# Two-layer edge-conditioned graph attention with hyperbolic edge scoring

A Trainium2 kernel in raw Bass, and a series of changes to it. Each change is traced through the code, then its result is given.

The kernel sorts the edges with four radix passes while it builds the first gather table. It then runs two attention layers, each with a pass per edge direction and a node update, then hyperbolic node and edge stages, and ends with a pass over the nodes. SP moves data between DRAM and SBUF, Pool gathers and scatters, PE transposes and multiplies into PSUM, ACT copies and applies functions, and DVE does scans and elementwise work. Nodes go in 20 chunks of 20 columns and attention edges in 50 groups of 4, with two slots each; `steps` and `pipelined` peel the first iterations and loop over the rest. All order between engines comes from hand-written semaphores, which `upto` offsets by run so that one set serves several layers. In `pe_node`, banks 2 to 4 and 5 to 7 take two matmul outputs, and the free halves of banks 4 and 7 take the next layer's scores.

## The inputs

The reference program's inputs, by name, type and shape:

~~~text
x: float32 [50000, 64]
src: int32 [25000]
dst: int32 [25000]
edge_weight: float32 [25000]
edge_weight1: float32 [25000, 1]
node_vec1: float32 [50000, 1]
L0_gnn_gat_W: float32 [2, 4, 64, 128]
L0_gnn_gat_asrc: float32 [2, 4, 2, 64]
L0_gnn_gat_adst: float32 [2, 4, 2, 64]
L0_gnn_gat_bias: float32 [2, 4, 128]
L0_gnn_mlp_W1: float32 [2, 576, 64]
L0_gnn_mlp_b1: float32 [2, 64]
L0_gnn_mlp_W2: float32 [2, 64, 64]
L0_gnn_mlp_b2: float32 [2, 64]
L0_gnn_ln_g: float32 [2, 64]
L0_gnn_ln_b: float32 [2, 64]
L1_gnn_lin_W: float32 [64, 64]
L1_gnn_bias: float32 [1, 64]
L1_gnn_att_W1: float32 [64, 130]
L1_gnn_att_b1: float32 [64]
L1_gnn_att_W2: float32 [1, 64]
L1_gnn_att_b2: float32 [1]
L1_gnn_ln_g: float32 [64]
L1_gnn_ln_b: float32 [64]
~~~

## The kernel

This version passes the check below. Parts that the changes do not touch are left out, as marked.

~~~python
import concourse.bass as bass
from concourse import mybir
from concourse.alu_op_type import AluOpType as ALU
from contextlib import ExitStack
N, E, D = 50000, 25000, 64
P = 125
TN, TE = N // P, E // P
L, R, H = 2, 4, 2
NCHUNK = 20
CE, CN = TE // NCHUNK, TN // NCHUNK
NTAB = TN // CE
ROW = D + 16
HROW = 2 * D + 1
RADIX = 256
BIG = 1e30
MAXNORM = 1.0 - 0.004
MIN_NORM = 1e-15
CLIP = 1.0 - 1e-7
GRP = 4
NGRP = TE // GRP
GROUPS = CN // GRP
REC = 5
SKIP = 1000000
def build(nc, a, out):
    fp32, i32 = mybir.dt.float32, mybir.dt.int32
    ACT = mybir.ActivationFunctionType
    X = mybir.AxisListType.X
    ctx = ExitStack()
    with ctx:
        def sb(name, shape, dt=fp32):
            return ctx.enter_context(nc.sbuf_tensor(name, shape, dt))
        def sem(name):
            return ctx.enter_context(nc.semaphore(name))
        def dram(name, shape):
            return nc.dram_tensor(name, shape, fp32, kind="Internal").ap()
# ... lines 36 to 44 left out
        def by_part(t):
            return t.rearrange("(p t) w -> p (t w)", p=P)
        def chunk(t, c, width, cols):
            return by_part(t)[:, bass.ds(c * (cols * width), cols * width)]
        arena = sb("arena", [128, 2 * TE * ROW])
        def area(at, cols, width):
            return arena[0:P, at:at + cols * width].rearrange("p (t w) -> p t w", w=width)
        G = [area(d * TE * ROW, TE, ROW) for d in range(2)]
        nodes = area(0, TN, D)
        edges_v = area(0, TE, D)
        SPARE = TN * D
        pool_a = sb("pool_a", [128, 2 * CE * HROW])
        pool_b = sb("pool_b", [128, 2 * CE * HROW])
        def slot_of(pool, s, cols, width):
            return pool[0:P, s * CE * HROW:s * CE * HROW + cols * width].rearrange("p (t w) -> p t w", w=width)
        scratch = sb("scratch", [128, 12 * TN])
# ... lines 61 to 118 left out
        def raw(parts, n):
            raw_at[0] += n
            return arena[0:parts, raw_at[0] - n:raw_at[0]]
# ... lines 122 to 132 left out
        ps = ctx.enter_context(nc.psum_tensor("ps", [128, 8 * 512], fp32))
        def bank(b, n=1):
            return ps[:, b * 512:(b + n) * 512]
        spacer = {k: sem(f"s_spacer_{k}") for k in ("sp", "act", "pool", "pe", "dve")}
        def hold(eng, who, s, value):
            if isinstance(value, int):
                if value > 0:
                    eng.wait_ge(s, value)
            else:
                eng.wait_ge(s, value)
                eng.sem_inc(spacer[who], 1)
        def steps(eng, n, body, at=0):
            if at == 0:
                for s in range(2):
                    body(0, s, s)
                at = 2
            with eng.Fori(at // 2, n // 2) as it:
                for s in range(2):
                    body(it, s, it * 2 + s)
        def pipelined(eng, n, depth, body, head=0):
            head = head or depth + depth % 2
            def peel(c):
                body(c // 2, c % 2, c, lambda k: 0 <= c - k < n)
            for c in range(head):
                peel(c)
            with eng.Fori(head // 2, n // 2) as it:
                for s in range(2):
                    body(it, s, it * 2 + s, lambda k: True)
            for c in range(n, n + depth):
                peel(c)
        def groups_by(c, s, lags, upto=-1):
            if isinstance(c, int):
                v = sum(GROUPS * min(max(c - k, 0), NCHUNK) for k in lags)
                v += sum(GROUPS for k in lags if k <= upto and 0 <= c - k < NCHUNK)
                return v, v % 2
            more = sum(1 for k in lags if k <= upto) - sum(lags)
            return c * (GROUPS * len(lags)) + GROUPS * more, (GROUPS * (len(lags) * s + more)) % 2
        class Signals(dict):
            run, per_run = 0, {}
            def upto(self, key, value):
                return self.run * self.per_run[key] + value if self.run else value
        def sems(name, names, slotted=()):
            made = Signals({k: sem(f"s_{name}_{k}") for k in names})
            made.update({k: [sem(f"s_{name}_{k}{s}") for s in range(2)] for k in slotted})
            return made
        def runs(made, n, per_run):
            out_ = []
            for k in range(n):
                ph = Signals(made)
                ph.run, ph.per_run = k, per_run
                out_.append(ph)
            return out_
        s_w = sem("s_weights_loaded")
        s_in = sem("s_edges_loaded")
        s_const = sem("s_constants")
        s_zeroed = sem("s_tables_zeroed")
        WP = sems("wprep", ("dve", "t", "tc", "mm", "act", "row"))
        TAB = sems("tab", ("tr", "trc", "mm", "rows"), ("load", "store"))
        SORT = runs(sems("sort", ("rec", "hist", "base", "staged"), ("scattered",)), 4,
                    dict(rec=16, hist=1, base=1, staged=NCHUNK, scattered=16 * TE // 2))
        ORD = runs(sems("order", ("diag", "bc", "done")), 2, dict(diag=1, bc=1, done=1))
        EDGE = runs(sems("edge", ("idx", "rows", "pair", "copied"), ("gathered", "permuted")), L,
                    dict(idx=3 * NCHUNK, rows=NCHUNK, pair=16 * NCHUNK, copied=NCHUNK, gathered=16 * TE, permuted=16 * TE // 2))
        att_runs = runs(sems("att", ("diag", "bc", "dve", "exp", "sums", "copied", "tr", "trc", "mm", "prod", "scan", "cv", "cvc", "carried", "stage"),
                             ("scattered",)), 2 * L,
                        dict(diag=3, bc=2, dve=1, exp=2, sums=1, copied=NGRP, tr=NGRP, trc=NGRP, mm=NGRP, prod=NGRP, scan=1, cv=1, cvc=1,
                             carried=1, stage=2 * NCHUNK, scattered=16 * TE // 2))
        ATT = [att_runs[2 * l:2 * l + 2] for l in range(L)]
        NODE = runs(sems("node", ("tr", "trc", "mm", "u", "th", "z", "zc", "sq", "var", "rstd", "h", "rows"), ("corr", "hin", "store")), L,
                    dict(tr=3 * GROUPS * NCHUNK, trc=3 * GROUPS * NCHUNK, mm=3 * GROUPS * NCHUNK, u=NCHUNK, th=NCHUNK, z=NCHUNK,
                         zc=NCHUNK, sq=NCHUNK, var=NCHUNK, rstd=NCHUNK, h=NCHUNK, rows=NCHUNK,
                         corr=16 * NCHUNK, hin=16 * NCHUNK // 2, store=16 * NCHUNK // 2))
        HYP = sems("hyp", ("act_asked", "pool_asked", "act", "pool", "used", "r0", "sq", "x0", "y", "point", "psq", "copied", "pq", "tr", "trc", "mm", "x1", "rows"), ("load", "store", "store2"))
        HE = sems("hedge", ("idx", "rows", "v", "sq", "act_asked", "pool_asked", "act", "pool", "pre", "gate", "scan", "cv", "cvc", "carried", "stage"), ("gathered", "scattered"))
        FIN = sems("fin", ("act_asked", "pool_asked", "act", "pool", "used1", "used2", "used3", "x", "sq", "sq0", "relu", "rows"), ("load1", "load2", "load3", "store"))
        s_link = sem("s_dve_link")
        block = ctx.enter_context(nc.Block())
        NCONST = 10
        SCORE_TILES = ((0, 16, 4 * 512 + 256), (16, CN, 7 * 512 + 256))
        NODE_LAGS = [(0, 1, 3), (0, 1)]
        V, A, T, GP = nc.vector, nc.scalar, nc.tensor, nc.gpsimd
        def cols(v, width=D):
            return v.unsqueeze(2).broadcast_to([P, v.shape[1], width])
        def rows_of(r, n):
            return r[0:P, :].unsqueeze(1).broadcast_to([P, n, D])
        def flat(v):
            return v.rearrange("p t w -> p (t w)")
        def chunk3(t, c, width, ncols):
            return chunk(t, c, width, ncols).rearrange("p (t w) -> p t w", w=width)
        def nchunk(c):
            return nodes[:, bass.ds(c * CN, CN), :]
        tab_rows = [area(s * CN * ROW, CN, ROW) for s in range(2)]
        n_h = [area((2 + s) * CN * ROW, CN, ROW) for s in range(2)]
        n_f, n_r, n_u, n_z, n_q = ([area(4 * CN * ROW + (2 * k + s) * CN * D, CN, D) for s in range(2)] for k in range(5))
        sp_a = [area(SPARE + s * CN * D, CN, D) for s in range(2)]
        sp_b = [area(SPARE + (2 + s) * CN * D, CN, D) for s in range(2)]
        sp_t = area(SPARE + 4 * CN * D, CN, D)
# ... lines 230 to 241 left out
        perm = g_src
        trv = [tr[:, s, :] for s in range(2)]
        weight_loads = []
        def bc(v, n=128):
            return v.rearrange("(a n) -> a n", a=1).broadcast_to([n, v.shape[0]])
# ... lines 247 to 266 left out
        NW = 16 * len(weight_loads)
        def sp_load_inputs(sp):
            for dst, name in ((dst_i[1][0:P, :], "dst"), (src_i[1][0:P, :], "src"), (off[0][0:P, 0, :], "edge_weight")):
                sp.dma_start(dst, a[name].rearrange("(p t) -> p t", p=P)).then_inc(s_in, 16)
            sp.dma_start(off[0][0:P, 1, :], a["edge_weight1"].rearrange("(p t) a -> p (t a)", p=P)).then_inc(s_in, 16)
            for dst, src in weight_loads:
                sp.dma_start(dst, src).then_inc(s_w, 16)
            sp.wait_ge(s_const, NCONST)
            for t in (corr_dram[0], corr_dram[1], agg_dram):
                with sp.Fori(0, NCHUNK) as c:
                    sp.dma_start(chunk(t, c, D, CN), zeros[0:P, :]).then_inc(s_zeroed, 16)
        def sp_table0(sp, at, n):
            def load(s, c):
                sp.dma_start(tab_rows[s][:, :, 0:D], chunk3(a["x"], c, D, CN)).then_inc(TAB["load"][s], 16)
            def store(s, c):
                hold(sp, "sp", TAB["rows"], c + 1)
                sp.dma_start(chunk(gat_table[0], c, ROW, CN), flat(tab_rows[s])).then_inc(TAB["store"][s], 16)
            if at == 0:
                for s in range(2):
                    load(s, s)
            with sp.Fori(at // 2, min(n, NCHUNK - 2) // 2) as it:
                for s in range(2):
                    store(s, it * 2 + s)
                    hold(sp, "sp", TAB["store"][s], it * 16 + 16)
                    load(s, it * 2 + s + 2)
            if n == NCHUNK:
                for s in range(2):
                    store(s, NCHUNK - 2 + s)
        def sp_sort(sp, k):
            for s in range(2):
                sp.wait_ge(SORT[k]["scattered"][s], SORT[k].upto("scattered", 16 * TE // 2))
            sp.dma_start(rec[0:P, :], by_part(rec_dram)).then_inc(SORT[k]["rec"], 16)
        def sp_pairs(sp, l):
            with sp.Fori(0, NCHUNK) as c:
                hold(sp, "sp", EDGE[l]["rows"], EDGE[l].upto("rows", c + 1))
                sp.dma_start(chunk(pair_dram, c, ROW, CE), flat(G[0][:, bass.ds(c * CE, CE), :])).then_inc(EDGE[l]["pair"], 16)
        def sp_node(sp, l):
            ph, table = NODE[l], gat_table[l]
            for d in range(2):
                for s in range(2):
                    sp.wait_ge(ATT[l][d]["scattered"][s], ATT[l][d].upto("scattered", 16 * TE // 2))
            def body(it, s, c, on):
                if on(0):
                    hold(sp, "sp", ph["u"], ph.upto("u", c - 1))
                    for d, to in enumerate((n_f, n_r)):
                        sp.dma_start(flat(to[s]), chunk(corr_dram[d], c, D, CN)).then_inc(ph["corr"][s], 16)
                    hold(sp, "sp", ph["z"], ph.upto("z", c - 1))
                    sp.dma_start(flat(n_h[s]), chunk(table, c, ROW, CN)).then_inc(ph["hin"][s], 16)
                if on(4):
                    hold(sp, "sp", ph["rows"], ph.upto("rows", c - 3))
                    if l + 1 < L:
                        sp.dma_start(chunk(gat_table[l + 1], c - 4, ROW, CN), flat(tab_rows[s])).then_inc(ph["store"][s], 16)
                    else:
                        sp.dma_start(chunk3(h2_dram, c - 4, D, CN), tab_rows[s][:, :, 0:D]).then_inc(ph["store"][s], 16)
            pipelined(sp, NCHUNK, 4, body)
            for s in range(2):
                sp.wait_ge(ph["store"][s], ph.upto("store", 16 * NCHUNK // 2))
        def sp_hyp(sp):
            ph = HYP
            def load(s, c):
                sp.dma_start(flat(sp_a[s]), chunk(h2_dram, c, D, CN)).then_inc(ph["load"][s], 16)
                sp.dma_start(flat(sp_b[s]), chunk(a["x"], c, D, CN)).then_inc(ph["load"][s], 16)
            for s in range(2):
                load(s, s)
            with sp.Fori(0, NCHUNK // 2 - 1) as it:
                for s in range(2):
                    hold(sp, "sp", ph["used"], ph.upto("used", it * 2 + s + 1))
                    load(s, it * 2 + s + 2)
            with sp.Fori(0, NCHUNK // 2) as it:
                for s in range(2):
                    hold(sp, "sp", ph["x0"], ph.upto("x0", it * 2 + s + 1))
                    sp.dma_start(chunk(x0_dram, it * 2 + s, D, CN), flat(sp_a[s])).then_inc(ph["store"][s], 16)
            with sp.Fori(0, NCHUNK // 2) as it:
                for s in range(2):
                    hold(sp, "sp", ph["rows"], ph.upto("rows", it * 2 + s + 1))
                    sp.dma_start(chunk(row_table, it * 2 + s, HROW, CN), flat(hyp_r[s])).then_inc(ph["store2"][s], 16)
                    sp.dma_start(chunk(col_table, it * 2 + s, HROW, CN), flat(hyp_c[s])).then_inc(ph["store2"][s], 16)
        def sp_final(sp):
            ph = FIN
            def pass_in(key, used, srcs):
                def load(s, c):
                    for to, t, w in srcs:
                        sp.dma_start(to[s], chunk3(t, c, w, CN)[:, :, 0:D]).then_inc(ph[key][s], 16)
                for s in range(2):
                    load(s, s)
                with sp.Fori(0, NCHUNK // 2 - 1) as it:
                    for s in range(2):
                        hold(sp, "sp", ph[used], it * 2 + s + 1)
                        load(s, it * 2 + s + 2)
            for s in range(2):
                sp.wait_ge(HE["scattered"][s], 16 * TE // 2)
# ... lines 358 to 363 left out
            with sp.Fori(0, NCHUNK // 2) as it:
                for s in range(2):
                    hold(sp, "sp", ph["rows"], ph.upto("rows", it * 2 + s + 1))
                    sp.dma_start(chunk(out, it * 2 + s, D, CN), flat(sp_b[s])).then_inc(ph["store"][s], 16)
            for s in range(2):
                sp.wait_ge(ph["store"][s], ph.upto("store", 16 * NCHUNK // 2))
        @block.sync
        def _(sp):
# ... lines 372 to 397 left out
        def pool_sort(gp, k, limit):
            if k:
                gp.wait_ge(SORT[k - 1]["rec"], SORT[k - 1].upto("rec", 16))
            def body(it, s, c):
                hold(gp, "pool", SORT[k]["staged"], SORT[k].upto("staged", c + 1))
                for j in range(CE):
                    gp.indirect_dma_start(rec_dram, bass.IndirectOffsetOnAxis(ap=place_i[0:P, s, j:j + 1], axis=0),
                                          rec_stage[0:P, s, j * REC:(j + 1) * REC], None,
                                          bounds_check=limit, oob_is_err=False).then_inc(SORT[k]["scattered"][s], 16)
            steps(gp, NCHUNK, body)
        def pool_gather(gp, dst, table, idx, limit, signal):
            gp.indirect_dma_start(dst, None, table, bass.IndirectOffsetOnAxis(ap=idx, axis=0),
                                  bounds_check=limit, oob_is_err=False).then_inc(signal, 16)
        def pool_edges(gp, l, limit, limit_e):
# ... lines 412 to 414 left out
            for s in range(2):
                gp.wait_ge(before["store"][s], before.upto("store", 16 * NCHUNK // 2))
            pool_ends(gp, ph, 0, (g_src, gat_table[l]), (g_dst, gat_table[l]), limit)
            gp.wait_ge(ORD[1]["done"], 2)
            gp.wait_ge(ph["pair"], ph.upto("pair", 16 * NCHUNK))
            def pairs(it, s, c, on):
# ... lines 421 to 426 left out
                if on(1):
                    hold(gp, "pool", ph["permuted"][1 - s], ph.upto("permuted", (it + s) * (16 * CE)))
                    GP.tensor_copy(G[1][:, bass.ds((c - 1) * CE, CE), :], perm[1 - s]).then_inc(ph["copied"], 1)
            pipelined(gp, NCHUNK, 1, pairs)
        def pool_ends(gp, ph, order, row_end, col_end, limit):
            def ends(it, s, c):
                hold(gp, "pool", ph["rows"], ph.upto("rows", c - 1))
                GP.tensor_copy(idx_a[0:P, s, :], src_i[order][0:P, bass.ds(c * CE, CE)]).then_inc(ph["idx"], 1)
                GP.tensor_copy(idx_b[0:P, s, :], dst_i[order][0:P, bass.ds(c * CE, CE)]).then_inc(ph["idx"], 1)
                hold(gp, "pool", ph["idx"], ph.upto("idx", c * 2 + 2))
                for j in range(CE):
                    pool_gather(gp, row_end[0][s][:, j, :], row_end[1], idx_a[0:P, s, j:j + 1], limit, ph["gathered"][s])
                    pool_gather(gp, col_end[0][s][:, j, :], col_end[1], idx_b[0:P, s, j:j + 1], limit, ph["gathered"][s])
            steps(gp, NCHUNK, ends)
# ... lines 441 to 451 left out
        def pool_node(gp, l):
            ph = NODE[l]
            def body(it, s, c):
                hold(gp, "pool", ph["var"], ph.upto("var", c + 1))
                GP.tensor_tensor(small[0:P, 4 + s, :], small[0:P, 2 + s, :], power[0:P, 1:2].broadcast_to([P, CN]), ALU.pow).then_inc(ph["rstd"], 1)
            steps(gp, NCHUNK, body)
        def pool_pow(gp, ph, n, out_, in_, which):
            gp.wait_ge(ph["pool_asked"], ph.upto("pool_asked", n + 1))
            GP.tensor_tensor(out_, in_, power[0:P, which:which + 1].broadcast_to([P, in_.shape[1]]), ALU.pow).then_inc(ph["pool"], 1)
        @block.gpsimd
        def _(gp):
# ... lines 463 to 472 left out
            pool_pow(gp, HYP, 0, bias_sc[0:P, 1:2], bias_sc[0:P, 0:1], 0)
            pool_pow(gp, HYP, 1, sc[3], sc[2], 1)
            pool_pow(gp, HYP, 2, sc[5], sc[4], 0)
            pool_pow(gp, HYP, 3, sc[4], sc[0], 0)
            pool_pow(gp, HYP, 4, sc[1], sc[11], 0)
            for s in range(2):
                gp.wait_ge(HYP["store2"][s], 32 * NCHUNK // 2)
            pool_ends(gp, HE, 1, (h_row, row_table), (h_col, col_table), limit)
            pool_pow(gp, HE, 0, sc[5][:, 0:TE], sc[3][:, 0:TE], 0)
# ... lines 482 to 488 left out
        def act_copy(dst, src):
            return A.activation(dst, src, ACT.Copy)
# ... lines 491 to 505 left out
        def act_groups(act, ph, base, parity, n):
            for j in range(n):
                b = (parity + j) % 2
                hold(act, "act", ph["mm"], ph.upto("mm", base + j - 1))
                hold(act, "act", ph["tr"], ph.upto("tr", base + j + 1))
                act_copy(trv[b][0:D, :], bank(b)[0:64, 0:GRP * P]).then_inc(ph["trc"], 1)
        def act_table0(act):
            def body(it, s, c):
                act_groups(act, TAB, c * GROUPS, s * GROUPS, GROUPS)
                hold(act, "act", TAB["mm"], (c + 1) * GROUPS)
                act_copy(tab_rows[s][:, :, D:ROW], bank(5)[0:P, 0:CN * 16].rearrange("p (t w) -> p t w", w=16)).then_inc(TAB["rows"], 1)
            steps(act, NCHUNK, body)
        def act_attention(act, l, d):
            ph = ATT[l][d]
            Es, Sf, F, B, mx, pp = att
            act.wait_ge(ph["dve"], ph.upto("dve", 1))
            A.activation(pp, F, ACT.Exp)
            A.activation(Sf, B, ACT.Exp).then_inc(ph["exp"], 1)
            act.wait_ge(ph["sums"], ph.upto("sums", 1))
            act_copy(carry4[0:P, 2:4, :], bank(7)[0:P, 0:8].rearrange("p (k s) -> p k s", k=2)).then_inc(ph["exp"], 1)
            def group(it, s, g, on):
                if on(0):
                    hold(act, "act", ph["tr"], ph.upto("tr", g - 1))
                    act_copy(grp_stage[0:P, s, :].rearrange("p (t w) -> p t w", w=D), G[d][:, bass.ds(g * GRP, GRP), 0:D]).then_inc(ph["copied"], 1)
                if on(1):
                    hold(act, "act", ph["mm"], ph.upto("mm", g - 2))
                    hold(act, "act", ph["tr"], ph.upto("tr", g))
                    act_copy(trv[1 - s][0:D, :], bank(1 - s)[0:64, 0:GRP * P]).then_inc(ph["trc"], 1)
            pipelined(act, NGRP, 1, group)
            act_carry(act, ph)
        def act_carry(act, ph):
            act.wait_ge(ph["cv"], ph.upto("cv", 1))
            act_copy(carry_v[0:P, :], bank(7)[0:P, 64:64 + D]).then_inc(ph["cvc"], 1)
        def act_node(act, l):
            ph, lags = NODE[l], NODE_LAGS[l]
            def copies(c, s, k):
                act_groups(act, ph, *groups_by(c, s, lags, k - 1), GROUPS)
            def body(it, s, c, on):
                if on(1):
                    hold(act, "act", ph["u"], ph.upto("u", c))
                    A.activation(n_u[1 - s], n_u[1 - s], ACT.Tanh).then_inc(ph["th"], 1)
                if on(2):
                    hold(act, "act", ph["zc"], ph.upto("zc", c - 1))
                    A.activation(n_q[s], n_z[s], ACT.Square).then_inc(ph["sq"], 1)
                if on(0):
                    copies(c, s, 0)
                if on(1):
                    copies(c, s, 1)
                if l + 1 < L and on(3):
                    copies(c, s, 3)
                    hold(act, "act", ph["mm"], ph.upto("mm", groups_by(c, s, lags, 3)[0]))
                    sc_ = tab_rows[1 - s][:, :, D:ROW]
                    for lo, hi, b in SCORE_TILES:
                        t = act_copy(sc_[:, lo:hi, :], ps[0:P, b:b + (hi - lo) * 16].rearrange("p (t w) -> p t w", w=16))
                    t.then_inc(ph["rows"], 1)
            pipelined(act, NCHUNK, 3 if l + 1 < L else 2, body)
        def act_square(act, ph, asked, told, value, out_, in_):
            hold(act, "act", ph[asked], value)
            A.activation(out_, in_, ACT.Square).then_inc(ph[told], 1)
        def act_square_in(act, it, s, c):
            hold(act, "act", FIN["load1"][s], it * 32 + 32)
            hold(act, "act", FIN["used1"], c - 1)
            A.activation(squares[s], sp_b[s], ACT.Square).then_inc(FIN["sq0"], 1)
        def act_logs(act, ph, n, c_, lp, lm):
            act.wait_ge(ph["act_asked"], ph.upto("act_asked", n + 1))
            A.activation(lp, c_, ACT.Ln, bias=1.0)
            A.activation(lm, c_, ACT.Ln, bias=1.0, scale=-1.0).then_inc(ph["act"], 1)
        def act_fn(act, ph, n, out_, in_, fn, **kw):
            act.wait_ge(ph["act_asked"], ph.upto("act_asked", n + 1))
            A.activation(out_, in_, fn, **kw).then_inc(ph["act"], 1)
        @block.scalar
        def _(act):
            act_weights(act)
            act_table0(act)
            for l in range(L):
                for d in range(2):
                    act_attention(act, l, d)
                act_node(act, l)
            act_fn(act, HYP, 0, bias_sc[0:P, 2:3], bias_sc[0:P, 1:2], ACT.Tanh)
            steps(act, NCHUNK, lambda it, s, c: act_square(act, HYP, "r0", "sq", c + 1, squares[s], nchunk(c)))
            act_logs(act, HYP, 1, sc[6], sc[7], sc[8])
            def linear(it, s, c, on):
                if on(0):
                    act_groups(act, HYP, c * GROUPS, s * GROUPS, GROUPS)
                if on(1):
                    hold(act, "act", HYP["mm"], c * GROUPS)
                    y = bank(2 + 3 * (1 - s), 3)[0:P, 0:CN * D].rearrange("p (t w) -> p t w", w=D)
                    act_copy(nchunk(c - 1), y)
                    A.activation(squares[1 - s], y, ACT.Square).then_inc(HYP["y"], 1)
            pipelined(act, NCHUNK, 1, linear)
            act_fn(act, HYP, 2, sc[6], sc[5], ACT.Tanh)
            steps(act, NCHUNK, lambda it, s, c: act_square(act, HYP, "point", "psq", c + 1, squares[s], nchunk(c)))
            act_logs(act, HYP, 3, sc[6], sc[7], sc[8])
            act.wait_ge(HYP["act_asked"], 5)
            def tables(it, s, c):
                hold(act, "act", HYP["store2"][s], it * 32)
                act_copy(hyp_r[s][:, :, 0:D], nchunk(c)).then_inc(HYP["x1"], 1)
                act_copy(hyp_c[s][:, :, 0:D], nchunk(c))
                for t in (hyp_r[s], hyp_c[s]):
                    last_ = act_copy(t[:, :, 2 * D], sc[11][:, bass.ds(c * CN, CN)])
                last_.then_inc(HYP["copied"], 1)
                act_groups(act, HYP, c * GROUPS + NCHUNK * GROUPS, s * GROUPS, GROUPS)
            steps(act, NCHUNK, tables)
            steps(act, NCHUNK, lambda it, s, c: act_square(act, HE, "v", "sq", c + 1, e_sq[s], edges_v[:, bass.ds(c * CE, CE), :]))
            act_logs(act, HE, 0, sc[6][:, 0:TE], sc[7][:, 0:TE], sc[8][:, 0:TE])
            def gate(it, s, c):
                hold(act, "act", HE["pre"], c + 1)
                A.activation(hyp_stage[s], edges_pre[:, bass.ds(c * CE, CE), :], ACT.Sigmoid).then_inc(HE["gate"], 1)
# ... lines 614 to 621 left out
            def relu(it, s, c):
                hold(act, "act", FIN["x"], c + 1 + 2 * NCHUNK)
                A.activation(squares[s], nchunk(c), ACT.Square)
                A.activation(nchunk(c), nchunk(c), ACT.Relu).then_inc(FIN["relu"], 1)
                hold(act, "act", FIN["relu"], c + 1)
                A.activation(products[s], nchunk(c), ACT.Square).then_inc(FIN["sq"], 1)
            steps(act, NCHUNK, relu)
            act_fn(act, FIN, 2, sc[4], sc[2], ACT.Tanh)
# ... lines 630 to 632 left out
        def mm(out_, w, x, start=True, stop=True):
            return T.matmul(out_, w, x, start=start, stop=stop)
# ... lines 635 to 664 left out
        def pe_transpose_group(pe, ph, b, value, tile):
            hold(pe, "pe", ph["trc"], ph.upto("trc", value - 1))
            for i in range(GRP):
                t = T.transpose(bank(b)[0:64, i * P:(i + 1) * P], tile(i), ident[0:P, 0:P])
            t.then_inc(ph["tr"], 1)
        def pe_groups(pe, ph, base, parity, n, tile, w, out_):
            def products(j):
                hold(pe, "pe", ph["trc"], ph.upto("trc", base + j + 1))
                b = (parity + j) % 2
                for i in range(GRP):
                    t = mm(out_(j * GRP + i), trv[b][0:w.shape[0], i * P:(i + 1) * P], w)
                t.then_inc(ph["mm"], 1)
            for j in range(n):
                pe_transpose_group(pe, ph, (parity + j) % 2, base + j, lambda i: tile(j * GRP + i))
                if j:
                    products(j - 1)
            products(n - 1)
        def out_tile(b, width):
            return lambda t: ps[0:P, b * 512 + t * width:b * 512 + (t + 1) * width]
        def pe_table0(pe, at, n):
            def body(it, s, c):
                hold(pe, "pe", TAB["load"][s], it * 16 + 16)
                hold(pe, "pe", TAB["rows"], c)
                pe_groups(pe, TAB, c * GROUPS, s * GROUPS, GROUPS, lambda t: tab_rows[s][:, t, 0:D], proj_w[0][:, :], out_tile(5, 16))
            steps(pe, n, body, at)
        def pe_sort(pe, k):
            pe.wait_ge(SORT[k]["hist"], SORT[k].upto("hist", 1))
            mm(bank(7)[0:P, 0:RADIX], tri_lt[0:P, 0:P], hist[0:P, :])
            mm(bank(7)[0:P, RADIX:2 * RADIX], ones[0:P, 0:P], hist[0:P, :]).then_inc(SORT[k]["base"], 1)
        def pe_order(pe, o):
            pe.wait_ge(ORD[o]["diag"], ORD[o].upto("diag", 1))
            for k in range(2):
                t = mm(bank(7)[0:P, k * 128:k * 128 + P], ones[0:P, 0:P], key_diag[0:P, k, 0:P])
            t.then_inc(ORD[o]["bc"], 1)
        def pe_carry(pe, ph, o, v_last):
            pe.wait_ge(ph["scan"], ph.upto("scan", 1))
            mm(bank(7)[0:P, 64:64 + D], carry_f[o][0:P, 0:P], v_last).then_inc(ph["cv"], 1)
        def pe_attention(pe, l, d):
            ph = ATT[l][d]
            for k in range(2):
                pe.wait_ge(ph["diag"], ph.upto("diag", k + 1))
                mm(bank(6)[0:P, 0:4 * P], ones[0:P, 0:P], diag[0:P, :, :].rearrange("p s q -> p (s q)")).then_inc(ph["bc"], 1)
            pe.wait_ge(ph["diag"], ph.upto("diag", 3))
            mm(bank(7)[0:P, 0:4], carry_f[d][0:P, 0:P], att[2][:, :, TE - 1])
            mm(bank(7)[0:P, 4:8], carry_b[d][0:P, 0:P], att[3][:, :, 0]).then_inc(ph["sums"], 1)
            def group(it, s, g, on):
                if on(0):
                    hold(pe, "pe", ph["copied"], ph.upto("copied", g + 1))
                    pe_transpose_group(pe, ph, s, g, lambda i: grp_stage[0:P, s, i * D:(i + 1) * D])
                if on(1):
                    hold(pe, "pe", ph["trc"], ph.upto("trc", g))
                    hold(pe, "pe", ph["prod"], ph.upto("prod", g - 2))
                    for i in range(GRP):
                        t = mm(bank(2 + 2 * (1 - s), 2)[0:P, i * 4 * D:(i + 1) * 4 * D], trv[1 - s][0:D, i * P:(i + 1) * P], edge_w[l][:, d, :])
                    t.then_inc(ph["mm"], 1)
            pipelined(pe, NGRP, 1, group)
            pe_carry(pe, ph, d, G[d][:, TE - 1, 0:D])
        def pe_node(pe, l):
            ph, lags = NODE[l], NODE_LAGS[l]
            def score_tile(t):
                lo, _, b = SCORE_TILES[t >= SCORE_TILES[0][1]]
                return ps[0:P, b + (t - lo) * 16:b + (t - lo + 1) * 16]
            def body(it, s, c, on):
                def groups(k, tile, w, out_):
                    pe_groups(pe, ph, *groups_by(c, s, lags, k - 1), GROUPS, tile, w[:, :], out_)
                if on(0):
                    if l + 1 < L:
                        hold(pe, "pe", ph["rows"], ph.upto("rows", c - 3))
                    hold(pe, "pe", ph["hin"][s], ph.upto("hin", it * 16 + 16))
                    hold(pe, "pe", ph["u"], ph.upto("u", c))
                    groups(0, lambda t: n_h[s][:, t, 0:D], dense_w[l], out_tile(2, D))
                if on(1):
                    hold(pe, "pe", ph["th"], ph.upto("th", c))
                    hold(pe, "pe", ph["z"], ph.upto("z", c - 1))
                    groups(1, lambda t: n_u[1 - s][:, t, :], mlp_w2[l], out_tile(5, D))
                if l + 1 < L and on(3):
                    hold(pe, "pe", ph["h"], ph.upto("h", c - 2))
                    hold(pe, "pe", ph["rows"], ph.upto("rows", c - 3))
                    hold(pe, "pe", ph["u"], ph.upto("u", min(c + 1, NCHUNK) if isinstance(c, int) else c + 1))
                    hold(pe, "pe", ph["z"], ph.upto("z", min(c, NCHUNK) if isinstance(c, int) else c))
                    groups(3, lambda t: tab_rows[1 - s][:, t, 0:D], proj_w[l + 1], score_tile)
            pipelined(pe, NCHUNK, 3 if l + 1 < L else 1, body)
        def pe_hyp(pe):
            ph = HYP
            def lin(it, s, c):
                hold(pe, "pe", ph["x0"], c + 1)
                hold(pe, "pe", ph["y"], c - 1)
                pe_groups(pe, ph, c * GROUPS, s * GROUPS, GROUPS, lambda t: sp_a[s][:, t, :], lin_t[:, :], out_tile(2 + 3 * s, D))
            steps(pe, NCHUNK, lin)
            def mlp(it, s, c):
                hold(pe, "pe", ph["x1"], c + 1)
                hold(pe, "pe", ph["pq"], c)
                pe_groups(pe, ph, c * GROUPS + NCHUNK * GROUPS, s * GROUPS, GROUPS, lambda t: hyp_r[s][:, t, 0:D], att_t[:, :], out_tile(2, 2 * D))
            steps(pe, NCHUNK, mlp)
        @block.tensor
        def _(pe):
            pe_weights(pe)
            pe.wait_ge(WP["dve"], 1)
            pe_table0(pe, 0, 6)
            pe_sort(pe, 0)
            pe_table0(pe, 6, 12)
            pe_sort(pe, 1)
            pe_table0(pe, 12, NCHUNK)
            pe_order(pe, 0)
            pe_sort(pe, 2)
            pe_sort(pe, 3)
            pe_order(pe, 1)
            for l in range(L):
                for d in range(2):
                    pe_attention(pe, l, d)
                pe_node(pe, l)
            pe_hyp(pe)
            pe_carry(pe, HE, 1, edges_v[:, TE - 1, :])
        @block.vector
        def _(dve):
            chain = [0]
            def link(ins, wait=True):
                chain[0] += 1
                ins.then_inc(s_link, 1)
                if wait:
                    dve.wait_ge(s_link, chain[0])
            def reset():
                if chain[0]:
                    dve.wait_ge(s_link, chain[0])
                    dve.sem_clear(s_link)
                    chain[0] = 0
            def done(s):
                if chain[0]:
                    dve.wait_ge(s_link, chain[0])
                dve.sem_inc(s, 1)
            def wait(s, v):
                hold(dve, "dve", s, v)
            def tt(o, x, y, op, w=True):
                link(V.tensor_tensor(o, x, y, op), w)
            def ts(o, x, s1, s2, op0, op1=None, w=True):
                link(V.tensor_scalar(o, x, s1, s2, op0, op1) if op1 is not None else V.tensor_scalar(o, x, s1, None, op0), w)
            def stt(o, x, s, y, op0, op1, w=True):
                link(V.scalar_tensor_tensor(o, x, s, y, op0, op1), w)
            def red(o, x, op=ALU.add, w=True):
                link(V.tensor_reduce(o, x, X, op), w)
            def copy(o, x, w=True):
                link(V.tensor_copy(o, x), w)
            def recip(o, x):
                link(V.reciprocal(o, x))
            def center(x, mean, n):
                red(mean, x)
                ts(mean, mean, -1.0 / D, None, ALU.mult)
                tt(x, x, cols(mean), ALU.add)
            def dot(o, x, y, tmp):
                tt(tmp, x, y, ALU.mult)
                sum64(o, tmp)
            def sum64(o, x):
                n = x.shape[1]
                red(part[0:P, 0:n * 8], x.rearrange("p t (a b) -> p t a b", a=8))
                red(o, part[0:P, 0:n * 8].rearrange("p (t a) -> p t a", a=8))
            asked = {}
            def ask(ph, who):
                key = (id(ph), who)
                asked[key] = asked.get(key, 0) + 1
                done(ph[who + "_asked"])
                dve.wait_ge(ph[who], asked[key])
# ... lines 826 to 954 left out
            def scan(o, d0, d1, init, op0, op1, back=False, w=False):
                if back:
                    o, d0, d1 = o[:, ::-1], d0[:, ::-1], d1[:, ::-1]
                link(V.tensor_tensor_scan(o, d0, d1, init, op0, op1), w)
            def attention(l, d):
                ph, o = ATT[l][d], d
                Es, Sf, F, B, mx, pp = att
                if d:
                    dve.wait_ge(EDGE[l]["copied"], EDGE[l].upto("copied", NCHUNK))
                for k, m in enumerate((keep, keep_b, first, last)):
                    ts(seg_off[0:P, k, :], m[o][0:P, :], BIG, -BIG, ALU.mult, ALU.add, w=False)
# ... lines 966 to 1012 left out
                reset()
                def group(it, s, g):
                    wait(ph["mm"], ph.upto("mm", g + 1))
                    pr = prod[0:P, :].rearrange("p (t s n) -> p t s n", t=GRP, s=4)
# ... lines 1017 to 1030 left out
            def carry_in(ph, v, o, tmp):
                with dve.Fori(0, NCHUNK) as c:
                    at = bass.ds(c * CE, CE)
                    tt(tmp, cols(first[o][0:P, at]), rows_of(carry_v, CE), ALU.mult)
                    tt(v[:, at, 0:D], v[:, at, 0:D], tmp, ALU.add)
                    reset()
                done(ph["carried"])
            def node_update(l):
                ph, lags = NODE[l], NODE_LAGS[l]
                z_ps = [bank(b, 3)[0:P, 0:CN * D].rearrange("p (t w) -> p t w", w=D) for b in (2, 5)]
                def body(it, s, c, on):
# ... lines 1042 to 1054 left out
                    if on(2):
# ... lines 1056 to 1058 left out
                        tt(z, z, rows_of(g_row[l], CN), ALU.mult)
                        wait(ph["store"][s], ph.upto("store", (it - 1) * 16))
                        tt(tab_rows[s][:, :, 0:D], z, rows_of(be_row[l], CN), ALU.add)
                        done(ph["h"] if l + 1 < L else ph["rows"])
                    if on(1):
                        wait(ph["sq"], ph.upto("sq", c))
                        red(small[0:P, 3 - s, :], n_q[1 - s])
                        ts(small[0:P, 3 - s, :], small[0:P, 3 - s, :], 1.0 / D, 1e-5, ALU.mult, ALU.add)
# ... lines 1067 to 1090 left out
            def scol(k, c):
                return sc[k][:, bass.ds(c * CN, CN)]
            def squares_sum(key, k, sums, value=0):
                def stage(s, c):
                    wait(ph[key], c + value)
                    sums(scol(k, c - 1), squares[1 - s])
                return stage
            def residual(it, s, c, on):
                if on(0):
                    wait(ph["load"][s], it * 32 + 32)
                    x = nchunk(c)
                    tt(x, sp_a[s], sp_b[s], ALU.add)
# ... lines 1103 to 1122 left out
            def linear(it, s, c, on):
                if on(0):
                    if not isinstance(c, int):
                        wait(ph["store"][s], it * 16)
                    tt(sp_a[s], nchunk(c), cols(scol(3, c)), ALU.mult)
                    done(ph["x0"])
# ... lines 1129 to 1155 left out
            reset()
            def point(it, s, c, on):
                if on(0):
                    x = nchunk(c)
# ... lines 1160 to 1175 left out
            for s in range(2):
                dve.wait_ge(ph["store"][s], 16 * NCHUNK // 2)
            done(ph["act_asked"])
            reset()
            def tables(it, s, c):
                r_, c_ = hyp_r[s], hyp_c[s]
                wait(ph["copied"], c + 1)
                wait(ph["mm"], (c + 1) * GROUPS + NCHUNK * GROUPS)
                pq = bank(2, 5)[0:P, 0:CN * 2 * D].rearrange("p (t w) -> p t w", w=2 * D)
# ... lines 1185 to 1192 left out
            def ecol(k, c=None):
                return sc[k][:, 0:TE] if c is None else sc[k][:, bass.ds(c * CE, CE)]
            def edge_points(it, s, c, on):
# ... lines 1196 to 1214 left out
                if on(1):
                    wait(ph["sq"], c)
                    sum64(ecol(3, c - 1), e_sq[1 - s])
                reset()
# ... lines 1219 to 1232 left out
            def mlp(it, s, c, on):
                if on(0):
                    pre = edges_pre[:, bass.ds(c * CE, CE), :]
                    tt(e_tmp[s], cols(ecol(10, c)), rows_of(hyp_row["wg"], CE), ALU.mult)
                    tt(pre, pre, e_tmp[s], ALU.add)
                    done(ph["pre"])
                if on(1):
                    pre = edges_pre[:, bass.ds((c - 1) * CE, CE), :]
                    wait(ph["gate"], c)
                    tt(pre, pre, hyp_stage[1 - s], ALU.mult)
                    tt(pre, pre, rows_of(hyp_row["w2"], CE), ALU.mult)
                    red(ecol(0, c - 1), pre)
                reset()
# ... lines 1246 to 1373 left out
            def output(it, s, c):
                wait(ph["store"][s], ph.upto("store", it * 16))
                tt(sp_b[s], nchunk(c), cols(scol(2, c)), ALU.mult)
                done(ph["rows"])
                reset()
            steps(dve, NCHUNK, output)
_INS = ["x", "src", "dst", "edge_weight", "edge_weight1",
# ... lines 1381 to 1383 left out
def kernel(**inputs):
# ... lines 1385 to 1389 left out
    for name in _INS:
        arr = np.ascontiguousarray(inputs[name])
        arrays["in_" + name] = arr
        aps[name] = nc.dram_tensor("in_" + name, arr.shape, mybir.dt.from_np(arr.dtype), kind="ExternalInput").ap()
    out = nc.dram_tensor("out", (N, D), mybir.dt.float32, kind="ExternalOutput").ap()
# ... lines 1395 to 1397 left out
~~~

## The check

Each version is built for the chip and then run in the instruction-level simulator with its race detector on. The run must end, and the outputs must be finite and agree with the reference within bounds. A version can fail by a data race (a PSUM bank conflict among them), a semaphore race, a deadlock, NaN or inf, wrong values, a read of memory that it has not written, or a refusal by the build. The simulator fills memory that was never written with NaN and refuses most reads of bytes that still belong to an earlier tile.

## Change 1, to the kernel above

~~~diff
--- before.py
+++ after.py
@@ -202,7 +202,7 @@
                     dict(tr=3 * GROUPS * NCHUNK, trc=3 * GROUPS * NCHUNK, mm=3 * GROUPS * NCHUNK, u=NCHUNK, th=NCHUNK, z=NCHUNK,
                          zc=NCHUNK, sq=NCHUNK, var=NCHUNK, rstd=NCHUNK, h=NCHUNK, rows=NCHUNK,
                          corr=16 * NCHUNK, hin=16 * NCHUNK // 2, store=16 * NCHUNK // 2))
-        HYP = sems("hyp", ("act_asked", "pool_asked", "act", "pool", "used", "r0", "sq", "x0", "y", "point", "psq", "copied", "pq", "tr", "trc", "mm", "x1", "rows"), ("load", "store", "store2"))
+        HYP = sems("hyp", ("act_asked", "pool_asked", "act", "pool", "used", "r0", "sq", "x0", "y", "yc", "point", "psq", "copied", "pq", "tr", "trc", "mm", "x1", "rows"), ("load", "store", "store2"))
         HE = sems("hedge", ("idx", "rows", "v", "sq", "act_asked", "pool_asked", "act", "pool", "pre", "gate", "scan", "cv", "cvc", "carried", "stage"), ("gathered", "scattered"))
         FIN = sems("fin", ("act_asked", "pool_asked", "act", "pool", "used1", "used2", "used3", "x", "sq", "sq0", "relu", "rows"), ("load1", "load2", "load3", "store"))
         s_link = sem("s_dve_link")
@@ -531,7 +531,7 @@
                     hold(act, "act", ph["mm"], ph.upto("mm", g - 2))
                     hold(act, "act", ph["tr"], ph.upto("tr", g))
                     act_copy(trv[1 - s][0:D, :], bank(1 - s)[0:64, 0:GRP * P]).then_inc(ph["trc"], 1)
-            pipelined(act, NGRP, 1, group)
+            pipelined(act, NGRP, 1, group, head=4)
             act_carry(act, ph)
         def act_carry(act, ph):
             act.wait_ge(ph["cv"], ph.upto("cv", 1))
@@ -717,7 +717,7 @@
                     for i in range(GRP):
                         t = mm(bank(2 + 2 * (1 - s), 2)[0:P, i * 4 * D:(i + 1) * 4 * D], trv[1 - s][0:D, i * P:(i + 1) * P], edge_w[l][:, d, :])
                     t.then_inc(ph["mm"], 1)
-            pipelined(pe, NGRP, 1, group)
+            pipelined(pe, NGRP, 1, group, head=4)
             pe_carry(pe, ph, d, G[d][:, TE - 1, 0:D])
         def pe_node(pe, l):
             ph, lags = NODE[l], NODE_LAGS[l]
~~~

The change adds an unused semaphore `yc` to `HYP` and passes `head=4` to `pipelined` in the attention loops of `act_attention` and `pe_attention`, so four steps are peeled instead of two. Two things are to be checked: whether the kernel's semaphores, `yc` included, fit the number available, and whether the peeled and looped steps still run each of the `NGRP` groups once, with unchanged semaphore values.

`sems` makes one semaphore per plain name and two per slotted name; `runs` makes none, since each `Signals(made)` shares them. The printed declarations give 5 spacers, 4 single ones before `WP`, 6 for `WP`, 8 for `TAB`, then 6, 3, 8, 17 and 18 for sort, order, edge, attention and node, 25 for `HYP` with `yc`, 19 for `HE`, 20 for `FIN`, and `s_link`. That is 140, against the 256 on the core, of which some are reserved (the 256 per NeuronCore is from the Trainium skill's page "Trainium Architecture — The Big Picture"). They fit.

`NGRP` is 200 // 4 = 50. With `head=4`, `peel` runs c = 0 to 3, `Fori(2, 25)` runs 4 to 49, and the closing `peel` runs 50, where only `on(1)` holds. Each engine does both halves of all 50 groups once.

For steps 2 and 3, `peel` passes `c // 2`, `c % 2` and `c`, which equal the loop's arguments, and `on(1)` is true there too. Values such as `ph.upto("tr", g - 1)` are the same numbers; `hold` with an integer only omits a wait for 0 and the spacer's `sem_inc`. PE and ACT keep every order.

Verdict: it passes the check.

Result: the version passed the check.

## Change 2, on top of change 1

~~~diff
--- before.py
+++ after.py
@@ -202,7 +202,7 @@
                     dict(tr=3 * GROUPS * NCHUNK, trc=3 * GROUPS * NCHUNK, mm=3 * GROUPS * NCHUNK, u=NCHUNK, th=NCHUNK, z=NCHUNK,
                          zc=NCHUNK, sq=NCHUNK, var=NCHUNK, rstd=NCHUNK, h=NCHUNK, rows=NCHUNK,
                          corr=16 * NCHUNK, hin=16 * NCHUNK // 2, store=16 * NCHUNK // 2))
-        HYP = sems("hyp", ("act_asked", "pool_asked", "act", "pool", "used", "r0", "sq", "x0", "y", "yc", "point", "psq", "copied", "pq", "tr", "trc", "mm", "x1", "rows"), ("load", "store", "store2"))
+        HYP = sems("hyp", ("act_asked", "pool_asked", "act", "pool", "used", "r0", "sq", "x0", "y", "point", "psq", "copied", "pq", "tr", "trc", "mm", "x1", "rows"), ("load", "store", "store2"))
         HE = sems("hedge", ("idx", "rows", "v", "sq", "act_asked", "pool_asked", "act", "pool", "pre", "gate", "scan", "cv", "cvc", "carried", "stage"), ("gathered", "scattered"))
         FIN = sems("fin", ("act_asked", "pool_asked", "act", "pool", "used1", "used2", "used3", "x", "sq", "sq0", "relu", "rows"), ("load1", "load2", "load3", "store"))
         s_link = sem("s_dve_link")
@@ -728,8 +728,6 @@
                 def groups(k, tile, w, out_):
                     pe_groups(pe, ph, *groups_by(c, s, lags, k - 1), GROUPS, tile, w[:, :], out_)
                 if on(0):
-                    if l + 1 < L:
-                        hold(pe, "pe", ph["rows"], ph.upto("rows", c - 3))
                     hold(pe, "pe", ph["hin"][s], ph.upto("hin", it * 16 + 16))
                     hold(pe, "pe", ph["u"], ph.upto("u", c))
                     groups(0, lambda t: n_h[s][:, t, 0:D], dense_w[l], out_tile(2, D))
~~~

The change removes `yc` from `HYP` and removes the wait on `rows` before `groups(0, ...)` in `pe_node`. Two things are to be checked: whether the matmuls of `groups(0, ...)` reach bank 4 only after `act_node` has copied the previous chunk's scores from it, and whether the matmuls of `groups(3, ...)` still overwrite `SCORE_TILES` only after those scores are copied.

`out_tile(2, D)` puts tile t at column 1024 + 64t, so only tiles 16 to 19, the fifth group of `groups(0, ...)`, fall in bank 4, which begins at column 2048. Its matmuls stand behind `hold(pe, "pe", ph["trc"], ph.upto("trc", base + j + 1))`. With lags (0, 1, 3), the base at step c is 15c - 20, so this asks for 15c - 15.

ACT raises `trc` past 15c - 20 only in `copies(c, s, 0)` of its step c, and the score copies of step c - 1 stand earlier in its program. The Trainium skill's page "PSUM — Partial Sum Buffer" gives ScalarE a strict FIFO queue and says an attached increment fires on completion. So bank 4 has been read before PE writes it. The fifth group of `groups(1, ...)`, in bank 7, waits for copies later still. Layer 1 never had the wait.

`groups(3, ...)` at step c still follows `hold(pe, "pe", ph["rows"], ph.upto("rows", c - 3))`. The preceding scores belong to chunk c - 4, whose copy raises `rows` to c - 3. The waits on `u` and `z` also stay, so DVE has left banks 4 and 7.

Verdict: it passes the check.

Result: the version passed the check.

## Change 3, on top of change 2

~~~diff
--- before.py
+++ after.py
@@ -728,6 +728,8 @@
                 def groups(k, tile, w, out_):
                     pe_groups(pe, ph, *groups_by(c, s, lags, k - 1), GROUPS, tile, w[:, :], out_)
                 if on(0):
+                    if l + 1 < L:
+                        hold(pe, "pe", ph["rows"], ph.upto("rows", c - 3))
                     hold(pe, "pe", ph["hin"][s], ph.upto("hin", it * 16 + 16))
                     hold(pe, "pe", ph["u"], ph.upto("u", c))
                     groups(0, lambda t: n_h[s][:, t, 0:D], dense_w[l], out_tile(2, D))
~~~

The change puts the wait for `rows` to reach `c - 3` back before `groups(0, ...)` in `pe_node`, for layers with `l + 1 < L`. Two things are to be checked: whether `act_node` can raise `rows` to `c - 3` without work that PE issues after the wait, and whether PE writes bank 4 only once the previous chunk's scores are copied from it.

At step c in layer 0 the restored line asks for c - 3, the count that ACT reaches with the scores of chunk c - 4 in its step c - 1. For those, ACT waits for `mm` at `groups_by(c, s, lags, 3)[0]`, which is 15(c - 1) - 5 = 15c - 20. PE's base on entering step c is also 15c - 20, so every matmul needed has been issued before the wait.

The last matmuls of step c - 1 waited for `trc` at 15c - 20, so ACT's Tanh, Square and transposed copies of that step are behind it. Only the two score copies remain, and they need nothing further. The first positive value is at c = 4: `rows` at 1, after 40 groups. Steps 0 to 3 give values of 0 or less, which `hold` skips.

In bank 4 the scores fill columns 256 to 511, and tiles 16 to 19 of `groups(0, ...)` fill 0 to 255. PE issues those matmuls after `rows` shows the copy complete. `groups(3, ...)` keeps its own waits on `rows`, `u` and `z`, so the bank changes hands in order.

Verdict: it passes the check.

Result: the version passed the check.

## Change 4, on top of change 2

~~~diff
--- before.py
+++ after.py
@@ -289,9 +289,8 @@
                     store(s, it * 2 + s)
                     hold(sp, "sp", TAB["store"][s], it * 16 + 16)
                     load(s, it * 2 + s + 2)
-            if n == NCHUNK:
-                for s in range(2):
-                    store(s, NCHUNK - 2 + s)
+            for s in range(2):
+                store(s, NCHUNK - 2 + s)
         def sp_sort(sp, k):
             for s in range(2):
                 sp.wait_ge(SORT[k]["scattered"][s], SORT[k].upto("scattered", 16 * TE // 2))
@@ -728,6 +727,8 @@
                 def groups(k, tile, w, out_):
                     pe_groups(pe, ph, *groups_by(c, s, lags, k - 1), GROUPS, tile, w[:, :], out_)
                 if on(0):
+                    if l + 1 < L:
+                        hold(pe, "pe", ph["rows"], ph.upto("rows", c - 3))
                     hold(pe, "pe", ph["hin"][s], ph.upto("hin", it * 16 + 16))
                     hold(pe, "pe", ph["u"], ph.upto("u", c))
                     groups(0, lambda t: n_h[s][:, t, 0:D], dense_w[l], out_tile(2, D))
~~~

The change makes `sp_table0` issue its two closing stores on every call, and puts the wait on `rows` back before `groups(0, ...)` in `pe_node`. Two things are to be checked: whether at every call of `sp_table0` `TAB["rows"]` can reach the values the closing stores wait for, and whether in `pe_node` `rows` can reach `c - 3` without work PE issues after the wait.

`pe_table0(pe, 0, 6)` needs `TAB["load"]`, which `sp_table0` raises, and stands before `pe_sort(pe, 0)`. So the call with `at == 0` comes ahead of `sp_sort(sp, 0)`, which waits for the scatters of pass 0. After its loop this call now runs `store(s, NCHUNK - 2 + s)`: for s = 0, `hold` asks `TAB["rows"]` for 19.

ACT raises `rows` once per chunk, after PE's matmuls for it. Chunks 12 to 19 belong to `pe_table0(pe, 12, NCHUNK)`, which PE issues only after `pe_sort(pe, 1)`, so `rows` stops at 12 or below. `pe_sort(pe, 1)` waits for `hist` at 2, the histogram of the records as pass 0 left them. Those enter `rec` through the DMA in `sp_sort(sp, 0)`, behind SP's closing stores. SP waits for ACT, ACT for PE's next chunks, PE for DVE's histogram, and DVE for SP's records.

In `pe_node`, ACT needs `mm` at 15c - 20 to raise `rows` to c - 3, and PE has issued those matmuls by step c. That place holds, but it lies after the table phase, where the four engines already block one another.

Verdict: it deadlocks.

Result: the version deadlocked.

~~~text
DeadlockException: Deadlock detected!
simulate(): machine quiescent with 17 timeline(s) still parked — deadlock:
  Core 0: PE waits for DVE, DVE waits for SP, SP waits for ACT, ACT waits for PE.
  The program has branches, so an instruction said to be still to come may never run.
  Core 0: PE is stuck at I-4663 (Matmult, kernel.py:633): s_sort_hist (Sem124) is 1 and must be >= 2. DVE I-8095 (EventSemaphore, just before kernel.py:805) would add 1, but comes 32 instructions after I-7994, where DVE is stuck; 2 more instructions would add to it.
  Core 0: DVE is stuck at I-7994 (TensorCopy, kernel.py:805): s_sort_rec (Sem123) is 0 and must be >= 16. SP I-184 (DMACopy, kernel.py:297) would add 16, but comes 3 instructions after I-179, where SP is stuck; 3 more instructions would add to it.
[cut]
~~~
